# A change to a kernel

A Trainium2 kernel in raw Bass. Each change is traced through the code before it is run; then its result is given, and at the end why.

## The inputs

From the reference program:

~~~python
kernel_name = 'mk_conv_attn_hybrid_d2_conv_nhwc768_r4_fec9df'
~~~

The reference program's inputs, by name, type and shape:

~~~text
x: float32 [4, 16, 16, 192]
L0_conv_gate_w: float32 [8, 192]
L0_conv_fc1_w: float32 [8, 512, 192]
L0_conv_fc1_b: float32 [8, 512]
L0_conv_fc2_w: float32 [8, 192, 512]
L0_conv_fc2_b: float32 [8, 192]
L0_conv_w1_w: float32 [512, 192]
L0_conv_w1_b: float32 [512]
L0_conv_w3_w: float32 [512, 192]
L0_conv_w3_b: float32 [512]
L0_conv_w2_w: float32 [192, 512]
L0_conv_w2_b: float32 [192]
L1_attn_w_qkv: float32 [576, 192]
L1_attn_w_out: float32 [192, 192]
L1_attn_b_out: float32 [192]
L1_ffn_w_gate: float32 [192, 16]
L1_ffn_expert_bias: float32 [16]
L1_ffn_wg: float32 [16, 192, 384]
L1_ffn_wu: float32 [16, 192, 384]
L1_ffn_wd: float32 [16, 384, 192]
L1_ffn_swg: float32 [192, 384]
L1_ffn_swu: float32 [192, 384]
L1_ffn_swd: float32 [384, 192]
~~~

## The kernel

This version passes the check below. Parts that the changes do not touch are left out, as marked.

~~~python
from contextlib import ExitStack
import numpy as np
import concourse.bass as bass
from concourse import mybir
ALU = mybir.AluOpType
ACT = mybir.ActivationFunctionType
AXX = mybir.AxisListType.X
F32 = mybir.dt.float32
F32R = mybir.dt.float32r
I32 = mybir.dt.int32
U32 = mybir.dt.uint32
P = 128
IMAGES, TOKENS_IMG = 4, 256
T = IMAGES * TOKENS_IMG
NT = T // P
C = 192
CH = 96
NCH = C // CH
# ... lines 19 to 22 left out
HC = HEADS // HPC
QKC = 2 * HC
HALF = T // 2
TOPK = 2
E0, I0 = 8, 512
E1, I1 = 16, 384
NB0 = TOPK * T // P + E0 - 1
NB1 = TOPK * T // P + E1 - 1
# ... lines 31 to 38 left out
C_SUBT = C_BLK + NB1 + 1
C_SUM = C_SUBT + NT * E1
C_LOW = C_SUM + HPC
C_ALL = C_LOW + 1
def constants():
    c = np.zeros((P, C_ALL), np.float32)
    n = np.arange(P)
    c[:, C_IDENT:C_IDENT + P] = np.eye(P)
    c[:, C_TRI:C_TRI + P] = n[:, None] < n[None, :]
    c[:, C_IOTA:C_IOTA + P] = n[None, :]
    g = np.arange(CH) // GROUP
    c[:CH, C_GAVG:C_GAVG + CH] = (g[:, None] == g[None, :]) / GROUP
    k = np.arange(TOKENS_IMG)
    c[:, C_MASK:C_MASK + TOKENS_IMG] = np.where(n[:, None] % 64 == k[None, :] % 64, 0.5, 1.0)
    k, j = np.arange(TOPK * NT) // NT, np.arange(TOPK * NT) % NT
    c[:, C_TOK1:C_TOK1 + TOPK * NT] = T * k[None, :] + NT * n[:, None] + j[None, :] + 1
    c[:, C_BLK:C_BLK + NB1 + 1] = P * np.arange(NB1 + 1)[None, :]
    e = np.arange(E1)
    c[:E1, C_SUBT:C_SUBT + NT * E1] = np.tile(e[:, None] < e[None, :], (1, NT))
# ... lines 58 to 60 left out
class Layer:
    def __init__(self, n, experts, blocks, inner, hid, sem):
        self.l, self.E, self.NB, self.I, self.IC, self.hid = n, experts, blocks, inner, inner // P, hid
# ... lines 64 to 78 left out
        self.slots_ps = sem(f"L{n}_slots_ps")
# ... lines 80 to 103 left out
def build(nc, d, out):
    with ExitStack() as ctx:
        def sb(name, shape, dt=F32):
            return ctx.enter_context(nc.sbuf_tensor(name, shape, dt))
        def sem(name):
            return ctx.enter_context(nc.semaphore(name))
        bank = ctx.enter_context(nc.psum_tensor("bank", [P, 8, 512], F32))
        ROW = (C, 2 * P)
        xn_rows = [nc.dram_tensor(f"xn_rows{l}", [T, ROW[l]], F32).ap() for l in range(2)]
        y_rows = [nc.dram_tensor(f"y_rows{l}", [TOPK * T, C], F32).ap() for l in range(2)]
        def by_tile(ap):
# ... lines 115 to 120 stand in the diff
        iota = const[:, C_IOTA:C_IOTA + P]
        gavg = const[0:CH, C_GAVG:C_GAVG + CH]
        mask = const[:, C_MASK:C_MASK + TOKENS_IMG]
        row1 = const[:, C_TOK1:C_TOK1 + TOPK * NT]
        blk_start = const[:, C_BLK:C_BLK + NB1 + 1]
        sum_row = const[:, C_SUM:C_SUM + HPC]
        minus_low = const[:, C_LOW:C_LOW + 1]
# ... lines 128 to 134 stand in the diff
        w13 = w_first[0:CH, o:o + NCH * 2 * I0].rearrange("p (k g i) -> p k g i", k=NCH, g=2)
        o += NCH * 2 * I0
        w2 = w_first[:, o:o + (I0 // P) * C].rearrange("p (i c) -> p i c", c=C)
        o += (I0 // P) * C
        hid0 = w_first[:, o:o + (I0 // P) * T].rearrange("p (i t) -> p i t", t=T)
        o += (I0 // P) * T
        x_t = w_first[0:CH, o:o + NCH * T].rearrange("p (k t) -> p k t", t=T)
        o += NCH * T
# ... lines 143 to 149 stand in the diff
        qkv_high = a
        assert o <= a
        a -= HC * C
        wo = w_first[:, a:a + HC * C].rearrange("p (k c) -> p k c", k=HC)
        a -= HC * TOKENS_IMG
        o_t = w_first[:, a:a + HC * TOKENS_IMG].rearrange("p (k t) -> p k t", k=HC)
        a -= 2 * TOKENS_IMG
        o_raw = w_first[:, a:a + 2 * TOKENS_IMG].rearrange("p (k t) -> p k t", k=2)
        behind = a_end - a
        a -= 3 * HC * T
        sb("before_attention", [P, a])
        q_parts = sb("q_parts", [P, HC, T], F32R)
# ... lines 162 to 173 stand in the diff
        EARLY = a // per_expert
        MIDDLE = (a + 3 * HC * T) // per_expert
        fc2_b = w_second[:, E0 * (I0 // P) * C:(E0 * (I0 // P) + E0) * C]
        w2_b = w_second[:, (E0 * (I0 // P) + E0) * C:(E0 * (I0 // P) + E0 + 1) * C]
        with nc.sbuf_tensor("scratch", [P, 4096], F32) as scratch:
            pass
        with nc.sbuf_tensor("xn_high", [P, NCH, T], F32R) as xn_high:
            with nc.sbuf_tensor("xn_low", [P, NCH, T], F32R) as xn_low:
                pass
        at_place = sb("at_place", [P, TOPK * NT, P], F32R)
        with nc.sbuf_tensor("w_parts_even", [P, 2 * I1], F32R) as w_parts_even:
# ... lines 185 to 189 left out
        def scratch_at(o, *dims):
            n = int(np.prod(dims))
# ... lines 192 to 195 left out
        xn_tok = sb("xn_tok", [P, NT, C])
        hid_room = sb("hid_room", [P, HALF])
        hid0 = [[hid0[:, ic, h * HALF:(h + 1) * HALF] for ic in range(I0 // P)] for h in range(2)]
        hid1 = [[hid_room[:], scratch[:, TABLES:TABLES + HALF], scratch[:, TABLES + HALF:TABLES + 2 * HALF]],
                [xn_tok[:].rearrange("p j c -> p (j c)")[:, ic * HALF:(ic + 1) * HALF] for ic in range(I1 // P)]]
        with nc.sbuf_tensor("w_parts_odd", [P, 2 * I1], F32R) as w_parts_odd:
            w_parts1 = [w_parts_even[:], w_parts_odd[:]]
        xn_t_room = sb("xn_t", [P, NCH, T])
        xn_t = xn_t_room[0:CH + 1]
# ... lines 205 to 212 left out
        gate_w = [sb("gate0", [CH, NCH, E0]), sb("gate1", [CH + 1, NCH, E1])]
# ... lines 214 to 216 left out
        logit = sb("logit", [P, NT, E1])
# ... lines 218 to 224 left out
        picked = sb("picked", [P, TOPK, NT, E1])
        SCAN_PAD = NT // 2
        scan = sb("scan", [P, 3, SCAN_PAD + NT, E1])
        before = sb("before", [P, NT + 1, E1])
        count_i = sb("count_i", [E1, 1], I32)
        count_i2 = sb("count_i2", [E1, 1], I32)
        padded = sb("padded", [E1, 1])
        padded_b = sb("padded_b", [E1, P])
        ended = sb("ended", [E1, NB1 + 1])
        blk_weights = sb("blk_weights", [1, 3, NB1 + 1], I32)
        at_rank = sb("at_rank", [P, TOPK, NT, E1])
# ... lines 236 to 255 left out
        y_back = [[y_back_at(w_first[:, o:o + TOPK * NT // 2 * C], NT // 2)
                   for o in (E0 * NCH * I0, E0 * NCH * I0 + NCH * 2 * I0 + (I0 // P) * (C + T))],
                  [y_back_at(w_first[:, o:o + TOPK * NT // 4 * C], NT // 4)
# ... lines 259 to 267 left out
        e1 = [w_first[:, o:o + 4 * TOKENS_IMG].rearrange("p (a b) -> p a b", a=4)
              for o in (0, 4 * TOKENS_IMG)] + [scratch_at(2048, 4, TOKENS_IMG)]
        LATE = -(-2 * 4 * TOKENS_IMG // per_expert)
        p2_t = [scratch_at(3072, 4, TOKENS_IMG),
                xn_t_room[:, 0, :].rearrange("p (a b) -> p a b", a=4),
                g_room[:].rearrange("p a (b c) -> p (a b) c", b=2)]
        s_const, s_gate0, s_sh0, s_fc1, s_fc2 = (sem(n) for n in (
            "const_loaded", "gate0_loaded", "shared0_loaded", "fc1_loaded", "fc2_loaded"))
        s_attw, s_gate1, s_sh1, s_w1a, s_w1b = (sem(n) for n in (
            "out_w_loaded", "gate1_loaded", "shared1_loaded", "gate_up_loaded", "down_loaded"))
# ... lines 278 to 283 stand in the diff
        act_c, dve_c, pool_c = sem("act_own"), sem("dve_own"), sem("pool_own")
        chan_ready, dev_ready = sem("chan_stats_ready"), sem("chan_dev_ready")
        gmean_ps, gvar_ps = sem("group_mean_in_psum"), sem("group_var_in_psum")
        var_ready, std_ready = sem("var_ready"), sem("std_ready")
        xn_t_ready = sem("xn_t_ready")
        tp_ps = sem("norm_transposed_in_psum")
        tp_out = sem("norm_transposes_copied")
        xn_stored = sem("xn_rows_stored")
        xn_tok_ready = sem("xn_tok_ready")
        layers = []
        for l, (E, NB, I) in enumerate(((E0, NB0, I0), (E1, NB1, I1))):
            layers.append(Layer(l, E, NB, I, (hid0, hid1)[l], sem))
        L0, L1 = layers
# ... lines 297 to 319 left out
        N_CHUNKS = N_HEADS // HPC
        PAIRS_CHUNK = HPC // 2
        VALUES, SUMS, SPREAD, PROJECT = 1, 2, 3, 4
        def chunk_at(p, lag):
            c = (p - lag + 1) // PAIRS_CHUNK - 1
            return None if (p - lag + 1) % PAIRS_CHUNK or c < 0 or c >= N_CHUNKS else c
        def image_at(p):
            c = chunk_at(p, PROJECT)
# ... lines 328 to 334 stand in the diff
                ["best0", "best1", "top2", 0, "pads", 1, "ended", "expert", "blocks", "places", 2, "slots", 3, "weights", 4, "diag0", 5,
                 "diag1", 6, 7]),
            1: ([(0, 1), (1, 0), "count", (1, 1), "rank", (2, 0), (2, 1), "expert", (3, 0), "slots", (3, 1), (4, 0),
                 (4, 1), (5, 0), (5, 1), "first rows", "out0", "out1"],
                ["best0", "best1", "top2", "pads", 0, "ended", "blocks", "places", "expert", 1, "slots", 2, 3,
                 "weights", 4, 5]),
        }
        SUM_BANKS = ((0, 3, 4, 5, 6, 7, 3, 4), (2, 3, 4, 0, 5, 6, 7, 1))
# ... lines 343 to 349 left out
        def bc(ap, axis, shape):
            return ap.unsqueeze(axis).to_broadcast(shape)
        block = ctx.enter_context(nc.Block())
        def bring_back(eng, L, k):
# ... lines 354 to 356 left out
            for q in range(parts):
                eng.dma_start(y_back[L.l][q][:, k], by_partition(y_rows[L.l][k * T:(k + 1) * T])
                              [:, q * NT // parts:(q + 1) * NT // parts]).then_inc(L.y_in[q], 16)
        def load_expert(eng, e):
            eng.dma_start(gate_up[:, e, 0], d["gate_up"][:, e]).then_inc(s_w1a, 16)
            eng.dma_start(gate_up[0:REST, e, 1], d["gate_up_rest"][:, e]).then_inc(s_w1a, 16)
        def store_rows(eng):
            eng.dma_start(by_partition(xn_rows[1])[:, :, 0:C], xn_tok[:]).then_inc(xn_stored, 16)
            eng.dma_start(by_partition(xn_rows[1])[:, :, C:], xn_tok[:, :, P:]).then_inc(xn_stored, 16)
        @block.sync
        def _(sp):
            for k in range(NCH):
                sp.dma_start(x_t[:, k], d["x_t"][:, k]).then_inc(s_x[k], 16)
            sp.dma_start(const[:, 0:C_TRI], d["const"][:, 0:C_TRI]).then_inc(s_const, 16)
            sp.dma_start(gate_w[0][:], d["gate0"]).then_inc(s_gate0, 16)
            sp.dma_start(w13, d["w13"]).then_inc(s_w13, 16)
            sp.dma_start(b13[:], d["b13"]).then_inc(s_w13, 16)
            sp.dma_start(const[:, C_TRI:], d["const"][:, C_TRI:]).then_inc(s_tables, 16)
            sp.dma_start(w2, d["w2"]).then_inc(s_sh0, 16)
            sp.dma_start(x_tok[:], by_tile(d["x"])).then_inc(x_tok_in, 16)
            sp.dma_start(w2_b, d["w2_b"]).then_inc(x_tok_in, 16)
            sp.dma_start(fc1[0:CH], d["fc1"]).then_inc(s_fc1, 16)
            sp.dma_start(fc1[CH:CH + 1, :, 1, :], d["fc1_b"]).then_inc(s_fc1, 16)
            sp.dma_start(fc2, d["fc2"]).then_inc(s_fc2, 16)
# ... lines 381 to 388 stand in the diff
            sp.dma_start(sh1d[:], d["sh1d"]).then_inc(s_sh1, 16)
            bring_back(sp, L0, 0)
            for s in L0.y_in[0:2]:
                sp.wait_ge(s, 16 * TOPK)
            sp.dma_start(wo, d["wo"]).then_inc(s_attw, 16)
            for e in range(LATE, EARLY):
                load_expert(sp, e)
            sp.wait_ge(x_biased, 1)
            sp.dma_start(w_second[:], d["down"]).then_inc(s_w1b, 16)
            sp.wait_ge(sc_ps, N_PAIRS)
            for e in range(EARLY, MIDDLE):
                load_expert(sp, e)
            sp.wait_ge(att_t_ps, N_PAIRS - 1)
            for e in range(LATE):
                load_expert(sp, e)
            sp.wait_ge(proj_ps, IMAGES)
            for e in range(MIDDLE, E1):
                load_expert(sp, e)
            bring_back(sp, L1, 0)
            for q in range(4):
                t = slice(q * NT // 4, (q + 1) * NT // 4)
                sp.wait_ge(L1.sum_ready, len(OWN[1]) + q + 1 if q < 3 else NT)
                sp.wait_ge(L1.own_sums, TOPK * min(q + 1, len(OWN[1])))
                sp.dma_start(by_tile(out)[:, t], x_tok[:, t]).then_inc(out_done, 16)
            sp.wait_ge(out_done, 16 * 4)
        def pool_blocks(pool, L):
            pool.wait_ge(L.slots_ready, 1)
            pool.wait_ge(xn_stored, (16, 48)[L.l])
            def gather(b):
                pool.indirect_dma_start(
                    rows[b % 2][:, 0:ROW[L.l]], None, xn_rows[L.l],
                    bass.IndirectOffsetOnAxis(slot_tok[:, b:b + 1].bitcast(U32), 0),
                    bounds_check=T - 1, oob_is_err=False).then_inc(L.rows_in[b % 2], 16)
            def scatter(b):
                pool.wait_ge(L.y_ready, b + 1)
                pool.indirect_dma_start(
                    y_rows[L.l], bass.IndirectOffsetOnAxis(slot_row[:, b:b + 1].bitcast(U32), 0), y[b % 2][:], None,
                    bounds_check=TOPK * T - 1, oob_is_err=False).then_inc(L.scattered[b % 2], 16)
# ... lines 427 to 437 left out
        def _(pool):
            fills = [(ones[:], 1.0), (rows[0][:], 0.0), (rows[1][:], 0.0),
                     (xn_t[CH:CH + 1, 1, :], 1.0), (rows_t[CH:CH + 1, 1, :], 1.0),
                     (v_tok[:, :, :, D:HG], 0.0), (v_tok[:, :, :, D:D + 1], 1.0),
                     (before[:, 0, :], 0.0), (scan[:], 0.0)]
            for n, (ap, v) in enumerate(fills):
                nc.gpsimd.memset(ap, v).then_inc(pool_c, 1)
                pool.wait_ge(pool_c, n + 1)
            nc.gpsimd.tensor_copy(rows_low[REST:], rows[0][REST:, 0:P]).then_inc(pool_c, 1)
            pool.wait_ge(pool_c, len(fills) + 1)
            pool.sem_inc(filled, 1)
            pool.wait_ge(x_tok_in, 32)
            nc.gpsimd.tensor_tensor(x_tok[:], x_tok[:], bc(w2_b, 1, [P, NT, C]), ALU.add).then_inc(x_biased, 1)
            pool_blocks(pool, L0)
            for c in range(N_CHUNKS):
# ... lines 453 to 455 left out
                nc.gpsimd.tensor_copy(o_inv_wide.rearrange("p a g d -> p (a g) d"),
                                      bc(o_inv[:].rearrange("p a g -> p (a g)"), 2, [P, 2 * HPC, HG])
                                      ).then_inc(wide_ready, 1)
            pool_blocks(pool, L1)
        def tp_bank(which, n):
            return 6 + n % 2 if which == 0 else (1, 2, 6, 7)[n] if which == 1 else (1, 2, 0, 7)[n]
        def act_norm_transposes(act, which, pairs):
            for n in pairs:
                act.wait_ge(tp_ps, which * (NT // 2) + n + 1)
                src = bank[:, tp_bank(which, n), :]
# ... lines 466 to 475 stand in the diff
            nc.scalar.sqrt(tiles, tiles).then_inc(std_ready, 1)
        def act_shared(act, L, s):
            ic = s % L.IC
            act.wait_ge(L.sh_a_ps, s + 1)
            if s >= 2:
                act.wait_ge(L.sh_h_ready, s - 1)
            if L.l == 0:
                ins = nc.scalar.activation(g_sh[s % 2][:], bank[:, 4 + s % 2, :], ACT.Gelu,
# ... lines 484 to 487 left out
        def act_rows(act, L, b):
            act.wait_ge(L.rows_t_ps, b + 1)
            if L.l:
                nc.scalar.copy(rows_t1, bank[:, 0, 0:P])
                nc.scalar.copy(rows_high, bank[:, 0, P:2 * P]).then_inc(L.rows_t_ready, 1)
                return
            nc.scalar.copy(rows_t[0:CH], bank[0:CH, 0, 0:NCH * P].rearrange("p (k t) -> p k t", k=NCH)
# ... lines 495 to 503 left out
        def rest_of(start):
            return w_first[0:REST, 2 * I1:][:, 0:(E1 - 1) * per_expert + 2 * I1][:, bass.ds(start, 2 * I1)]
        def act_part(act, L, b, u):
# ... lines 507 to 509 left out
            nc.scalar.copy(w_parts1[u][0:REST], rest_of(start)).then_inc(L.part_high, 1)
        def act_blocks_last(act, L):
            act.wait_ge(L.expert_ready, len(L.sizes))
            act.wait_ge(s_w1a, 32 * E1)
            act.wait_ge(L.slots_ps, 1)
# ... lines 515 to 522 left out
                for u in range(2):
                    b = i * 2 + (u + 1)
                    act_block(act, L, b)
                    act_rows(act, L, b + 1)
                    act_part(act, L, b + 2, 1 - u)
            for b in (L.NB - 2, L.NB - 1):
                act_block(act, L, b)
                act_rows(act, L, b + 1)
# ... lines 531 to 538 stand in the diff
                    act_block(act, L, b)
                    act_rows(act, L, b + 1)
        @block.scalar
        def _(act):
            act.wait_ge(var_ready, 1)
            nc.scalar.sqrt(grp_rstd[:], grp_rstd[:]).then_inc(std_ready, 1)
            for s in range(2 * L0.IC):
                act_shared(act, L0, s)
                if s == 0:
                    act_norm_transposes(act, 0, range(NT // 2))
                if s == 3:
                    act.wait_ge(L0.gap_ready, 1)
                    nc.scalar.activation(gap_e[:], gap[:], ACT.Exp).then_inc(L0.gap_exp, 1)
# ... lines 552 to 557 stand in the diff
            act_std(act, 1, 1)
            for n in range(2 * QKC):
                c, half = n % QKC, n // QKC
                if n == SECOND_HALF:
                    act_norm_transposes(act, 1, (2, 3))
                act.wait_ge(qk_ps, n + 1)
                if c < HC:
                    if n >= 2:
                        act.wait_ge(parts_ready, n - 1)
                    ins = nc.scalar.copy(q_high[n % 2][:].bitcast(F32R), bank[:, n % 6, :])
                else:
                    ins = nc.scalar.mul(k_high[:, c - HC, half * HALF:(half + 1) * HALF], bank[:, n % 6, :],
# ... lines 570 to 586 left out
            def out_copy(c):
# ... lines 588 to 590 left out
                nc.scalar.copy(o_raw[:, c % 2, :], bank[:, 6, 0:TOKENS_IMG]).then_inc(o_raw_ready, 1)
            def value_copy(n):
                act.wait_ge(v_ps, n + 1)
                nc.scalar.copy(v_tok[:, 2 * n:2 * n + 2, :, 0:D].rearrange("p j h d -> p (j h) d"),
                               bank[:, 6 + n % 2, 0:2 * C].rearrange("p (m d) -> p m d", d=D)).then_inc(v_out, 1)
            act.wait_ge(filled, 1)
# ... lines 597 to 603 left out
            for p in STEPS:
# ... lines 605 to 608 left out
                if chunk_at(p, VALUES) is not None:
# ... lines 610 to 625 left out
        def _(dve):
# ... lines 627 to 638 left out
            go(v.tensor_tensor(chan_dev[:], chan_mv[:, :, 0], grp_mean[:], ALU.subtract))
# ... lines 640 to 646 left out
            for img in range(IMAGES):
                for k in range(NCH):
                    n = k * IMAGES + img
                    span = slice(img * TOKENS_IMG, (img + 1) * TOKENS_IMG)
                    v.tensor_scalar(xn_t[0:CH, k, span], x_t[:, k, span], grp_mean[:, n:n + 1],
                                    grp_rstd[:, n:n + 1], ALU.subtract, ALU.mult).then_inc(xn_t_ready, 1)
            def route(L, stage):
                E, NBP = L.E, L.NB + 1
                if stage in ("best0", "best1"):
                    half = int(stage[-1])
                    tiles = range(half * NT // 2, (half + 1) * NT // 2)
                    dve.wait_ge(L.logits_ps, half + 1)
# ... lines 659 to 661 left out
                    dve.wait_ge(L.logits_read, half + 1)
# ... lines 663 to 667 left out
                elif stage == "top2":
                    v.tensor_tensor(gap[:], top8[:, :, 1], top8[:, :, 0], ALU.subtract).then_inc(L.gap_ready, 1)
# ... lines 670 to 672 left out
                    iota_e = bc(iota[:, 0:E], 1, [P, NT, E])
                    for k in range(TOPK):
                        step(v.tensor_tensor(picked[:, k, :, 0:E], iota_e,
                                             bc(choice[:, :, k], 2, [P, NT, E]), ALU.is_equal))
                    join()
                    dve.wait_ge(filled, 1)
                    go(v.tensor_tensor(scan[:, 0, SCAN_PAD:, 0:E], picked[:, 0, :, 0:E], picked[:, 1, :, 0:E], ALU.add))
                    for n, back in enumerate((1, 2, 4)):
                        dst = scan[:, n + 1, SCAN_PAD:, 0:E] if n < 2 else before[:, 1:, 0:E]
                        ins = v.tensor_tensor(dst, scan[:, n, SCAN_PAD:, 0:E],
# ... lines 683 to 686 left out
                elif stage == "weights":
# ... lines 688 to 691 left out
                elif stage in ("diag0", "diag1"):
                    k = int(stage[-1])
                    dve.wait_ge(L.slots_ps, 1)
                    for j in range(NT):
                        v.tensor_scalar(diag_w[:, k * NT + j, :], ident, weight[:, k, j:j + 1], None, ALU.mult
                                        ).then_inc(L.diag_ready, 1)
                elif stage == "pads":
# ... lines 699 to 705 left out
                elif stage == "ended":
# ... lines 707 to 711 left out
                    go(v.tensor_tensor(at_rank[:, :, :, 0:E], picked[:, :, :, 0:E], bc(rank, 1, [P, TOPK, NT, E]),
# ... lines 713 to 719 left out
                elif stage == "expert":
                    dve.wait_ge(L.expert_ps, 1)
                    for g, size in enumerate(L.sizes):
                        v.tensor_scalar(blk_weights[:, g, 0:NBP], bank[0:1, 3, 264:264 + NBP], float(E - 1),
                                        float(size), ALU.min, ALU.mult).then_inc(L.expert_ready, 1)
                elif stage == "blocks":
                    n = TOPK * NT
                    go(v.tensor_tensor(eq_blk[:, :, 0:NBP], bc(iota[:, 0:NBP], 1, [P, n, NBP]),
                                       bc(slot_f[:, 1, :], 2, [P, n, NBP]), ALU.is_equal))
                    v.tensor_tensor(in_blk[:, :, 0:NBP], eq_blk[:, :, 0:NBP], bc(row1, 2, [P, n, NBP]), ALU.mult
                                    ).then_inc(L.in_blk_ready, 1)
                elif stage == "places":
                    n = TOPK * NT
                    for m in range(0, n, n // 4):
                        m = slice(m, m + n // 4)
                        v.tensor_tensor(at_place[:, m], bc(iota, 1, [P, n // 4, P]),
                                        bc(slot_f[:, 0, m], 2, [P, n // 4, P]), ALU.is_equal
                                        ).then_inc(L.at_place_ready, 1)
                elif stage == "slots":
                    dve.wait_ge(L.slots_ps, 1)
                    row = bank[:, 6, 0:NBP]
                    go(v.tensor_scalar(empty[:, 0:NBP], row, 0.0, float(EMPTY_ROW + 1), ALU.is_equal, ALU.mult))
                    go(v.scalar_tensor_tensor(slot_row[:, 0:NBP], row, -1.0, empty[:, 0:NBP], ALU.add, ALU.add))
                    v.tensor_scalar(slot_tok[:, 0:NBP], slot_row[:, 0:NBP], EMPTY_ROW | (T - 1), None,
                                    ALU.bitwise_and).then_inc(L.slots_ready, 1)
            def shared(L, s):
                half, ic = s // L.IC, s % L.IC
                dve.wait_ge(L.sh_c_ps, s + 1)
                dve.wait_ge(L.sh_g_ready, s + 1)
                if L.l and half:
                    dve.wait_ge(xn_stored, 48)
                    dve.wait_ge(tp_ps, NT // 2 * 3)
                dst = L.hid[half][ic]
                if L.l == 0:
                    ins = v.scalar_tensor_tensor(dst, bank[:, 1 + s % 2, :], b13[:, 1, ic:ic + 1],
                                                 g_sh[s % 2][:], ALU.add, ALU.mult)
                else:
                    ins = v.tensor_tensor(dst, bank[:, 1 + s % 2, :], g_sh[s % 2][:], ALU.mult)
# ... lines 758 to 763 left out
            def add_own(L, js):
                tiles = NT // len(y_back[L.l])
                dve.wait_ge(L.y_in[js[0] // tiles], 16 * TOPK)
                first = TOPK * OWN[L.l].index(js[0])
                for k in range(TOPK):
                    for i, j in enumerate(js):
                        if k == 0:
                            dve.wait_ge(L.sum_ready, sum_no(L, j))
                        else:
                            dve.wait_ge(L.own_sums, first + i + 1)
                        v.scalar_tensor_tensor(x_tok[:, j, :], y_back[L.l][j // tiles][:, k, j % tiles, :],
# ... lines 775 to 784 stand in the diff
                v.tensor_copy(hid_t[:, 0:L.I], bank[:, 7, 0:L.I]).then_inc(L.hid_t_ready, 1)
            def product(L, b):
                dve.wait_ge(L.up_ps, b + 1)
                dve.wait_ge(L.gate_act, b + 1)
                v.tensor_tensor(act_h[:, 0:I1], bank[:, 6, 0:I1], act_g[:], ALU.mult).then_inc(L.hid_ready, 1)
            def result(L, b, u, turn):
                if L.l == 0:
                    at = dve.value_load(blk_weights[0:1, 2, bass.ds(b, 1)], min_val=0, max_val=(E0 - 1) * C)
# ... lines 793 to 800 left out
            def part_low(L, b, u, start):
                dve.wait_ge(L.part_high, b + 1)
                v.tensor_tensor(w_parts1[u][REST:], rest_of(start), w_parts1[u][0:REST].bitcast(F32), ALU.subtract
                                ).then_inc(L.part_low, 1)
            def rows_low_part(L, b):
                dve.wait_ge(L.rows_t_ready, b + 1)
                v.tensor_tensor(rows_low[0:REST], bank[0:REST, 0, P:2 * P], rows_high[0:REST].bitcast(F32), ALU.subtract
# ... lines 808 to 817 left out
            def blocks_last(L):
                dve.wait_ge(L.expert_ready, len(L.sizes))
                dve.wait_ge(s_w1a, 32 * E1)
# ... lines 821 to 854 left out
            def ln_stats(half):
                tiles = range(half * NT // 2, (half + 1) * NT // 2)
# ... lines 857 to 862 left out
                t = slice(tiles[0], tiles[-1] + 1)
                v.tensor_scalar(tok_rstd[:, t], tok_mv[:, t, 1], 1e-5, None, ALU.add).then_inc(var_ready, 1)
            def ln_rows(which, half):
                tiles = range(half * NT // 2, (half + 1) * NT // 2)
                t = slice(tiles[0], tiles[-1] + 1)
                dve.wait_ge(std_ready, 2 * which + half)
                go(v.reciprocal(tok_rstd[:, t], tok_rstd[:, t]))
                for j in tiles:
                    v.tensor_scalar(xn_tok[:, j, :], x_tok[:, j, :], tok_mv[:, j, 0:1], tok_rstd[:, j:j + 1],
                                    ALU.subtract, ALU.mult).then_inc(xn_tok_ready, 1)
# ... lines 873 to 877 left out
            for s in plan[0][1]:
                stage(L0, s)
            blocks(L0)
            for j in OWN[0]:
                add_tile(L0, j)
            add_own(L0, OWN[0])
            for j in (0, 1):
                add_tile(L0, j)
            dve.wait_ge(L0.sum_ready, NT // 2)
            dve.wait_ge(L0.own_sums, TOPK * len(OWN[0]))
            ln_stats(0)
            ln_rows(1, 0)
            def xn_low_parts(pairs):
# ... lines 891 to 898 stand in the diff
                    xn_low_parts((0, 1))
            dve.wait_ge(L0.sum_ready, NT)
            ln_stats(1)
            ln_rows(1, 1)
            for n in range(2 * QKC):
                c, half = n % QKC, n // QKC
                if n == SECOND_HALF:
                    xn_low_parts((2, 3))
                span = slice(half * HALF, (half + 1) * HALF)
# ... lines 908 to 911 left out
                else:
                    ins = v.scalar_tensor_tensor(k_low[:, c - HC, span], bank[:, n % 6, :], D ** -0.5,
                                                 k_high[:, c - HC, span].bitcast(F32), ALU.mult, ALU.subtract)
# ... lines 915 to 948 left out
            for p in STEPS:
# ... lines 950 to 955 left out
                if chunk_at(p, SUMS) is not None:
# ... lines 957 to 959 left out
                if chunk_at(p, SPREAD) is not None:
# ... lines 961 to 963 left out
                if image_at(p) is not None:
# ... lines 965 to 978 left out
        def _(pe):
            def tile(j):
                return slice(j * P, (j + 1) * P)
            def route(L, stage):
                E, NBP = L.E, L.NB + 1
                if stage == "count":
                    pe.wait_ge(L.before_ready, 1)
                    pe.matmul(bank[0:E, 3, 256:257], before[:, NT, 0:E], ones[:, 0:1],
                              start=True, stop=True).then_inc(L.count_ps, 1)
                elif stage == "rank":
                    pe.wait_ge(L.pads_ready, 1)
                    pe.wait_ge(s_tables, 16)
                    pe.wait_ge(tp_out, NT // 2)
                    dst = bank[:, 7, 0:NT * E].rearrange("p (j e) -> p j e", e=E)
                    subt = const[0:E, C_SUBT:C_SUBT + NT * E1].rearrange("p (j e) -> p j e", e=E1)[:, :, 0:E]
                    pe.matmul(dst, tri, scan[:, 0, SCAN_PAD:, 0:E], start=True, stop=False)
                    pe.matmul(dst, ones[:], before[:, 0:NT, 0:E], start=False, stop=False)
                    pe.matmul(dst, padded_b[0:E, :], subt, start=False, stop=True)
                    pe.matmul(bank[0:E, 3, 260:261], subt[:, 0, :], padded[0:E, :], start=True, stop=False)
                    pe.matmul(bank[0:E, 3, 260:261], ident[0:E, 0:E], padded[0:E, :], start=False, stop=True
                              ).then_inc(L.rank_ps, 1)
                elif stage == "expert":
# ... lines 1001 to 1003 left out
                elif stage == "slots":
                    n = TOPK * NT
                    pe.wait_ge(L.in_blk_ready, 1)
                    dst = bank[:, 6, 0:NBP]
                    for m in range(n):
                        if m % (n // 4) == 0:
                            pe.wait_ge(L.at_place_ready, m // (n // 4) + 1)
                        ins = pe.matmul(dst, at_place[:, m, :], in_blk[:, m, 0:NBP],
                                        start=(m == 0), stop=(m == n - 1))
                    ins.then_inc(L.slots_ps, 1)
            def logits(L, j):
# ... lines 1015 to 1017 left out
                for k in range(NCH):
                    kr = rows_k if k == 1 else CH
                    ins = pe.matmul(bank[:, 3, j * L.E:(j + 1) * L.E], xn_t[0:kr, k, tile(j)],
# ... lines 1021 to 1023 left out
            def shared(L, s, g):
                half, ic = s // L.IC, s % L.IC
# ... lines 1026 to 1029 left out
                for k in range(NCH):
                    ins = pe.matmul(bank[:, bk + s % 2, :], w[:, k, g, ic * P:(ic + 1) * P],
                                    xn_t[0:CH, k, half * HALF:(half + 1) * HALF],
                                    start=(k == 0), stop=(k == NCH - 1))
                ins.then_inc(done, 1)
            def out_tile(L, j):
                w = w2 if L.l == 0 else sh1d[:]
                half = j // (NT // 2)
                pe.wait_ge(L.sh_h_ready, (half + 1) * L.IC)
# ... lines 1039 to 1049 left out
                for ic in range(L.IC):
                    ins = pe.matmul(sum_at(L, j), L.hid[half][ic][:, tile(j % (NT // 2))], w[:, ic, :],
# ... lines 1052 to 1062 left out
            def rows_transpose(L, b, u, n):
                pe.wait_ge(L.rows_in[u], (n + 1) * 16)
                n = P if L.l else CH
                for k in range(NCH):
                    ins = pe.transpose(bank[0:n, 0, tile(k)], rows[u][:, k * n:(k + 1) * n], ident)
                ins.then_inc(L.rows_t_ps, 1)
            def weights(L, b, g):
                tensor, size = (w_first, w_second)[g], L.sizes[g]
# ... lines 1071 to 1074 left out
            def first(L, b, w, u):
# ... lines 1076 to 1082 left out
                else:
# ... lines 1084 to 1087 left out
                    for g, done in enumerate((L.first_ps, L.up_ps)):
# ... lines 1089 to 1091 left out
            def hid_transpose(L, b):
                pe.wait_ge(L.hid_ready, b + 1)
                for ic in range(L.IC):
                    ins = pe.transpose(bank[:, 7, tile(ic)], act_h[:, tile(ic)], ident)
# ... lines 1096 to 1107 left out
            def blocks(L, w0):
# ... lines 1109 to 1114 left out
                else:
                    pe.wait_ge(s_w1a, 32 * E1)
# ... lines 1117 to 1147 left out
            pe.wait_ge(filled, 1)
            def stage(L, s):
# ... lines 1150 to 1155 left out
                elif s == "first rows":
                    rows_transpose(L, 0, 0, 0)
                elif s in ("out0", "out1", "out2"):
                    out_tile(L, int(s[-1]))
                elif s == "logits":
# ... lines 1161 to 1165 left out
                elif s == "rows":
                    for n in range(NT // 2):
                        if n >= 2:
                            pe.wait_ge(tp_out, n - 1)
                        for m in range(2):
                            for k in range(NCH):
                                ins = pe.transpose(bank[:, tp_bank(0, n), (m * NCH + k) * CH:(m * NCH + k + 1) * CH],
                                                   xn_t[0:CH, k, tile(2 * n + m)], ident[0:CH, 0:CH])
# ... lines 1174 to 1176 left out
            for s in plan[0][0]:
                stage(L0, s)
                if s == "first rows":
                    pe.wait_ge(L0.expert_ready, len(L0.sizes))
                    w0 = weights(L0, 0, 0)
            blocks(L0, w0)
            def norm_transposes(which, half):
                for n in (2 * half, 2 * half + 1):
# ... lines 1185 to 1192 stand in the diff
            for j in (0, 1, 4, 5):
                add_experts(L0, j)
            pe.wait_ge(L0.sum_ready, sum_no(L0, 1))
            out_tile(L0, 6)
            add_experts(L0, 6)
            norm_transposes(1, 0)
# ... lines 1199 to 1220 stand in the diff
                if p >= 2:
                    pe.wait_ge(e1_ready, p - 1)
                for qt in range(2):
                    q0 = img * TOKENS_IMG + qt * P
                    for part in (k_high, k_low):
                        for m in pair:
                            h = m % HEADS
                            r = slice(HG * (h % HPC), HG * (h % HPC + 1))
                            ins = pe.matmul(bank[:, m % 4, qt * 256:(qt + 1) * 256], q_parts[r, h // HPC, q0:q0 + P],
                                            part[r, h // HPC, img * TOKENS_IMG:(img + 1) * TOKENS_IMG],
                                            start=(part is k_high), stop=(part is k_low))
                ins.then_inc(sc_ps, 1)
            def values(n):
# ... lines 1234 to 1245 stand in the diff
            scores(1)
            for n in range(3):
                values(n)
            pe.wait_ge(parts_ready, 2 * QKC)
            scores(2)
            values(3)
            def att_transpose(p):
                pe.wait_ge(att_ready, p + 1)
                for m in range(2):
                    for kt in range(2):
                        for qt in range(2):
                            ins = pe.transpose(bank[:, 4 + m, (kt * 2 + qt) * P:(kt * 2 + qt + 1) * P],
                                               e1[p % 3][:, 2 * m + qt, tile(kt)], ident)
# ... lines 1259 to 1281 left out
            def spread_inverses(c):
# ... lines 1283 to 1285 left out
                elif c:
                    pe.wait_ge(o_ready, c)
                for qt in range(2):
                    ins = pe.transpose(bank[:, 7, tile(qt)], o_inv_wide[:, qt].rearrange("p g d -> p (g d)"), ident)
# ... lines 1290 to 1299 left out
            def chunk_stages(p):
# ... lines 1301 to 1303 left out
                for lag, stage_of in stages:
                    if chunk_at(p, lag) is not None:
                        stage_of(chunk_at(p, lag))
                if image_at(p) is not None:
                    project(image_at(p))
            def keep_busy(n):
                for _ in range(n):
                    pe.matmul(bank[:, 4, 0:TOKENS_IMG], ident, mask, start=True, stop=True)
            for p in range(N_PAIRS):
# ... lines 1313 to 1315 left out
                if chunk_at(p, VALUES) is None and image_at(p) is None:
# ... lines 1317 to 1327 left out
            pe.wait_ge(tp_out, NT + 2)
# ... lines 1329 to 1335 left out
            pe.wait_ge(tp_out, NT // 2 * 3)
# ... lines 1337 to 1348 left out
                    add_experts(L1, j)
_OUT = ((4, 16, 16, C), "float32")
def kernel(**inputs):
    import concourse.bacc as bacc
    from concourse.bass_utils import run_bass_kernel_spmd
    a = {k: np.asarray(v) for k, v in inputs.items()}
    def chunks(w):
        return w.reshape(NCH, CH, -1).transpose(1, 0, 2)
# ... lines 1357 to 1362 stand in the diff
    gate_up = np.stack([a["L1_ffn_wg"], a["L1_ffn_wu"]], 0)
    arrays = {
        "x": x,
        "x_t": chunks(x.T),
        "const": constants(),
        "gate0": chunks(a["L0_conv_gate_w"].T),
        "w13": np.stack([chunks(a["L0_conv_w1_w"].T), chunks(a["L0_conv_w3_w"].T)], 2),
        "b13": np.stack([a["L0_conv_w1_b"].reshape(-1, P).T, a["L0_conv_w3_b"].reshape(-1, P).T], 1),
        "w2": a["L0_conv_w2_w"].T.reshape(I0 // P, P, C).transpose(1, 0, 2),
        "fc2_b": np.broadcast_to(a["L0_conv_fc2_b"].reshape(1, -1), (P, E0 * C)),
        "w2_b": np.broadcast_to(a["L0_conv_w2_b"].reshape(1, C), (P, C)),
        "fc1": a["L0_conv_fc1_w"].transpose(2, 0, 1).reshape(NCH, CH, E0, I0).transpose(1, 2, 0, 3),
# ... lines 1375 to 1382 stand in the diff
        "gate_up": gate_up[:, :, :P].transpose(2, 1, 0, 3),
        "gate_up_rest": gate_up[:, :, P:].transpose(2, 1, 0, 3),
        "down": a["L1_ffn_wd"].reshape(E1, I1 // P, P, C).transpose(2, 0, 1, 3).reshape(P, -1),
        "sh1": np.stack([chunks(a["L1_ffn_swg"]), chunks(a["L1_ffn_swu"])], 2),
        "sh1d": a["L1_ffn_swd"].reshape(I1 // P, P, C).transpose(1, 0, 2),
    }
    arrays = {k: np.ascontiguousarray(v) for k, v in arrays.items()}
    nc = bacc.Bacc("TRN2", target_bir_lowering=False, num_devices=1)
    d = {k: nc.dram_tensor(f"in_{k}", v.shape, mybir.dt.from_np(v.dtype), kind="ExternalInput").ap()
         for k, v in arrays.items()}
    out = nc.dram_tensor("out_0", (T, C), F32, kind="ExternalOutput").ap()
    build(nc, d, out)
    r = run_bass_kernel_spmd(nc, [{f"in_{k}": v for k, v in arrays.items()}], core_ids=[0])
    return r.results[0]["out_0"].reshape(_OUT[0])
~~~

## The check

Each version is built for the chip and then run in the instruction-level simulator with its race detector on. The run must end, and the outputs must be finite and agree with the reference within bounds. A version can fail by a data race, a semaphore race, a deadlock, NaN or inf, wrong values, a read of memory that it has not written, or a refusal by the build. The simulator fills memory that was never written with NaN and refuses most reads of bytes that still belong to an earlier tile.

## Change 1, to the kernel above

~~~diff
--- before.py
+++ after.py
@@ -115,6 +115,7 @@
             return ap.rearrange("(j p) c -> p j c", p=P)
         def by_partition(ap):
             return ap.rearrange("(p j) c -> p j c", j=NT)
+        REST = C - P
         const = sb("const", [P, C_ALL])
         ident = const[:, C_IDENT:C_IDENT + P]
         tri = const[:, C_TRI:C_TRI + P]
@@ -128,7 +129,6 @@
         ones = sb("ones", [P, P])
         with nc.sbuf_tensor("w_first", [P, E1 * NCH * 2 * I1], F32) as w_first:
             pass
-        REST = C - P
         gate_up = w_first[:].rearrange("p (e k i) -> p e k i", e=E1, k=2)
         fc1 = w_first[0:CH + 1, 0:E0 * NCH * I0].rearrange("p (e k i) -> p e k i", e=E0, k=NCH)
         o = E0 * NCH * I0
@@ -143,7 +143,7 @@
         a_end = E1 * NCH * 2 * I1
         a = a_end - (NCH * QKC * P + NCH * C)
         qkv_size = a_end - a
-        wqkv = w_first[0:CH, a:a_end]
+        wqkv = w_first[:, a:a_end]
         a -= NT * HEADS * HG
         v_tok = w_first[:, a:a + NT * HEADS * HG].rearrange("p (j h d) -> p j h d", j=NT, h=HEADS)
         a -= qkv_size
@@ -162,12 +162,13 @@
         k_high = sb("k_high", [P, HC, T], F32R)
         k_low = sb("k_low", [P, HC, T], F32R)
         sb("behind_scores", [P, qkv_high - (a_end - behind)])
-        w_high = sb("w_high", [P, qkv_size], F32R)[0:CH]
+        w_high = sb("w_high", [P, qkv_size], F32R)
         sb("v_room", [P, a_end - qkv_high - 2 * qkv_size])
-        w_low = sb("w_low", [P, qkv_size], F32R)[0:CH]
-        def w_parts(k, c, m):
-            o = NCH * QKC * P + k * C if c is None else (k * QKC + c) * P
-            return w_high[:, o:o + m], w_low[:, o:o + m]
+        w_low = sb("w_low", [P, qkv_size], F32R)
+        QKV = QKC * P + C
+        def w_parts(c):
+            o, m = (QKC * P, C) if c is None else (c * P, P)
+            return w_high[:, o:o + m], w_low[:, o:o + m], w_high[:, QKV + o:QKV + o + m]
         w_second = sb("w_second", [P, E1 * (I1 // P) * C])
         fc2 = w_second[:, 0:E0 * (I0 // P) * C]
         per_expert = NCH * 2 * I1
@@ -278,6 +279,7 @@
         s_x = [sem(f"x_loaded_chunk{k}") for k in range(NCH)]
         s_qkvw, w_high_ready, w_low_ready, xn_low_ready = (
             sem("qkv_w_loaded"), sem("qkv_w_high_ready"), sem("qkv_w_low_ready"), sem("xn_low_ready"))
+        low_zeros, xn_rest_ready = sem("xn_low_zeros"), sem("xn_rest_ready")
         s_w13, s_tables = sem("w13_loaded"), sem("tables_loaded")
         filled = sem("fills_done")
         x_tok_in, s_fc2b, x_biased = sem("x_tok_loaded"), sem("fc2_bias_loaded"), sem("x_biased")
@@ -328,7 +330,7 @@
             return c // HC if c is not None and c % HC == HC - 1 else None
         STEPS = range(N_PAIRS + PROJECT)
         SUMS_AT = TOKENS_IMG
-        PASSES = ((0, 0), (1, 0), (0, 1))
+        PASSES = ((0, 0, 0), (1, 0, 0), (0, 1, 0), (2, 0, 1), (2, 1, 1))
         plan = {
             0: (["logits", (0, 0), (0, 1), "rows", (1, 0), "count", (1, 1), "rank", (2, 0), "expert", (2, 1), (3, 0),
                  (3, 1), "slots", (4, 0), (4, 1), (5, 0), (5, 1), (6, 0), (6, 1), "first rows", (7, 0), (7, 1)],
@@ -381,8 +383,7 @@
             sp.dma_start(fc2_b, d["fc2_b"]).then_inc(s_fc2b, 16)
             sp.wait_ge(tp_out, NT // 2)
             sp.dma_start(by_partition(xn_rows[0]), xn_tok[:]).then_inc(xn_stored, 16)
-            sp.dma_start(wqkv[:, 0:NCH * QKC * P], d["wqk"].rearrange("p k c m -> p (k c m)")).then_inc(s_qkvw, 16)
-            sp.dma_start(wqkv[:, NCH * QKC * P:], d["wv"].rearrange("p k c -> p (k c)")).then_inc(s_qkvw, 16)
+            sp.dma_start(wqkv, d["wqkv"]).then_inc(s_qkvw, 16)
             sp.dma_start(gate_w[1][0:CH], d["gate1"]).then_inc(s_gate1, 16)
             sp.dma_start(gate_w[1][CH:CH + 1, 1, :], d["bias1"]).then_inc(s_gate1, 16)
             sp.dma_start(sh1[:], d["sh1"]).then_inc(s_sh1, 16)
@@ -466,10 +467,17 @@
                 if which == 0:
                     ins = nc.scalar.copy(xn_tok[:, 2 * n:2 * n + 2, :],
                                          src[:, 0:2 * C].rearrange("p (j c) -> p j c", c=C))
+                elif which == 1:
+                    ins = nc.scalar.copy(xn_high[:, 0, 2 * n * P:(2 * n + 2) * P], src[:, 0:2 * P])
                 else:
-                    ins = nc.scalar.copy((xn_high if which == 1 else xn_t)[0:CH, :, 2 * n * P:(2 * n + 2) * P],
+                    ins = nc.scalar.copy(xn_t[0:CH, :, 2 * n * P:(2 * n + 2) * P],
                                          src[0:CH].rearrange("p (k t) -> p k t", k=NCH))
                 ins.then_inc(tp_out, 1)
+            if which == 1:
+                for n in pairs:
+                    for r in (0, REST):
+                        nc.scalar.copy(xn_high[r:r + REST, 1, 2 * n * P:(2 * n + 2) * P],
+                                       bank[0:REST, tp_bank(which, n), 2 * P:]).then_inc(xn_rest_ready, 1)
         def act_std(act, which, half):
             act.wait_ge(var_ready, 2 * which + half)
             tiles = tok_rstd[:, half * NT // 2:(half + 1) * NT // 2]
@@ -531,8 +539,9 @@
         def act_blocks(act, L):
             act_block(act, L, 0)
             act_rows(act, L, 1)
-            act.wait_ge(s_qkvw, 32)
-            nc.scalar.copy(w_high, wqkv).then_inc(w_high_ready, 1)
+            act.wait_ge(s_qkvw, 16)
+            nc.scalar.copy(w_high[:, 0:QKV], wqkv[:, 0:QKV]).then_inc(w_high_ready, 1)
+            nc.scalar.copy(w_high[0:REST, QKV:], wqkv[0:REST, QKV:]).then_inc(w_high_ready, 1)
             with act.Fori(0, (L.NB - 1) // 2) as i:
                 for u in range(2):
                     b = i * 2 + (u + 1)
@@ -552,6 +561,10 @@
                 if s == 6:
                     act_rows(act, L0, 0)
             act_blocks(act, L0)
+            act.wait_ge(filled, 1)
+            act.wait_ge(L0.slots_ps, 1)
+            nc.scalar.copy(xn_low[REST:, 1, :].rearrange("p (a b) -> p a b", b=E1),
+                           bc(before[REST:, 0, :], 1, [P - REST, T // E1, E1])).then_inc(low_zeros, 1)
             bring_back(act, L0, 1)
             act_std(act, 1, 0)
             act_norm_transposes(act, 1, (0, 1))
@@ -775,10 +788,15 @@
                                                weight[:, k, j:j + 1], x_tok[:, j, :], ALU.mult, ALU.add
                                                ).then_inc(L.own_sums, 1)
             def w_low_parts():
-                dve.wait_ge(w_high_ready, 1)
-                for q in range(4):
-                    q = slice(q * qkv_size // 4, (q + 1) * qkv_size // 4)
+                for q in range(2):
+                    dve.wait_ge(w_high_ready, 1)
+                    q = slice(q * QKV // 2, (q + 1) * QKV // 2)
                     v.tensor_tensor(w_low[:, q], wqkv[:, q], w_high[:, q].bitcast(F32), ALU.subtract
+                                    ).then_inc(w_low_ready, 1)
+                for q in range(2):
+                    dve.wait_ge(w_high_ready, 2)
+                    q = slice(QKV + q * QKV // 2, QKV + (q + 1) * QKV // 2)
+                    v.tensor_tensor(w_high[REST:, q], wqkv[0:REST, q], w_high[0:REST, q].bitcast(F32), ALU.subtract
                                     ).then_inc(w_low_ready, 1)
             def hid_copy(L, b):
                 dve.wait_ge(L.hid_t_ps, b + 1)
@@ -891,8 +909,13 @@
                 for n in pairs:
                     dve.wait_ge(tp_out, NT // 2 + n + 1)
                     t = slice(2 * n * P, (2 * n + 2) * P)
-                    v.tensor_tensor(xn_low[0:CH, :, t], bank[0:CH, tp_bank(1, n), :].rearrange("p (k t) -> p k t", k=NCH),
-                                    xn_high[0:CH, :, t].bitcast(F32), ALU.subtract).then_inc(xn_low_ready, 1)
+                    v.tensor_tensor(xn_low[:, 0, t], bank[:, tp_bank(1, n), 0:2 * P], xn_high[:, 0, t].bitcast(F32),
+                                    ALU.subtract).then_inc(xn_low_ready, 1)
+                for n in pairs:
+                    dve.wait_ge(xn_rest_ready, 2 * n + 1)
+                    t = slice(2 * n * P, (2 * n + 2) * P)
+                    v.tensor_tensor(xn_low[0:REST, 1, t], bank[0:REST, tp_bank(1, n), 2 * P:],
+                                    xn_high[0:REST, 1, t].bitcast(F32), ALU.subtract).then_inc(xn_low_ready, 1)
             for j in range(NT // 2, NT):
                 add_tile(L0, j)
                 if j == NT - 2:
@@ -1185,8 +1208,14 @@
                     pe.wait_ge(xn_tok_ready, (which - 1) * NT + 2 * (n + 1))
                     for k in range(NCH):
                         for m in range(2):
-                            ins = pe.transpose(bank[0:CH, tp_bank(which, n), (k * 2 + m) * P:(k * 2 + m + 1) * P],
-                                               xn_tok[:, 2 * n + m, k * CH:(k + 1) * CH], ident)
+                            dst = bank[:, tp_bank(which, n), (k * 2 + m) * P:(k * 2 + m + 1) * P]
+                            row = xn_tok[:, 2 * n + m, :]
+                            if which == 2:
+                                ins = pe.transpose(dst[0:CH], row[:, k * CH:(k + 1) * CH], ident)
+                            elif k == 0:
+                                ins = pe.transpose(dst, row[:, 0:P], ident)
+                            else:
+                                ins = pe.transpose(dst[0:REST], row[:, P:], ident)
                     ins.then_inc(tp_ps, 1)
             for j in range(6):
                 out_tile(L0, j)
@@ -1199,22 +1228,26 @@
             pe.wait_ge(L0.sum_ready, sum_no(L0, 2))
             out_tile(L0, 7)
             add_experts(L0, 7)
-            pe.wait_ge(xn_low_ready, 2)
+            pe.wait_ge(low_zeros, 1)
             pe.wait_ge(w_low_ready, 4)
             for n in range(2 * QKC):
                 c, half = n % QKC, n // QKC
                 if n == SECOND_HALF:
                     norm_transposes(1, 1)
                     pe.wait_ge(L0.sum_ready, NT)
-                if n == QKC:
-                    pe.wait_ge(xn_low_ready, 4)
+                if c == 0:
+                    pe.wait_ge(tp_out, NT // 2 + 2 * (half + 1))
                 if n >= 6:
                     pe.wait_ge(parts_ready, n - 5)
-                for k in range(NCH):
-                    w, x = w_parts(k, c, P), [a[0:CH, k, half * HALF:(half + 1) * HALF] for a in (xn_high, xn_low)]
-                    for g, h in PASSES:
-                        ins = pe.matmul(bank[:, n % 6, :], w[g], x[h], start=(k == 0 and (g, h) == PASSES[0]),
-                                        stop=(k == NCH - 1 and (g, h) == PASSES[-1]))
+                w = w_parts(c)
+                for i, (g, low, k) in enumerate(PASSES):
+                    if c == 0 and i == 2:
+                        pe.wait_ge(xn_low_ready, 4 * half + 2)
+                    if c == 0 and i == 3:
+                        pe.wait_ge(xn_rest_ready, 4 * half + 4)
+                        pe.wait_ge(xn_low_ready, 4 * half + 4)
+                    x = (xn_low if low else xn_high)[:, k, half * HALF:(half + 1) * HALF]
+                    ins = pe.matmul(bank[:, n % 6, :], w[g], x, start=(i == 0), stop=(i == len(PASSES) - 1))
                 ins.then_inc(qk_ps, 1)
             def scores(p):
                 pair, img = (2 * p, 2 * p + 1), 2 * p // HEADS
@@ -1234,12 +1267,11 @@
                 if n >= 2:
                     pe.wait_ge(v_out, n - 1)
                 for m in range(2):
-                    for k in range(NCH):
-                        w, x = w_parts(k, None, C), [a[0:CH, k, tile(2 * n + m)] for a in (xn_high, xn_low)]
-                        for g, h in PASSES:
-                            ins = pe.matmul(bank[:, 6 + n % 2, m * C:(m + 1) * C], x[h], w[g],
-                                            start=(k == 0 and (g, h) == PASSES[0]),
-                                            stop=(k == NCH - 1 and (g, h) == PASSES[-1]))
+                    w = w_parts(None)
+                    for i, (g, low, k) in enumerate(PASSES):
+                        x = (xn_low if low else xn_high)[:, k, tile(2 * n + m)]
+                        ins = pe.matmul(bank[:, 6 + n % 2, m * C:(m + 1) * C], x, w[g],
+                                        start=(i == 0), stop=(i == len(PASSES) - 1))
                 ins.then_inc(v_ps, 1)
             pe.wait_ge(parts_ready, QKC + 4)
             scores(0)
@@ -1357,6 +1389,7 @@
     x = a["x"].reshape(T, C)
     qkv = a["L1_attn_w_qkv"].reshape(3, HEADS, D, C)
     qk = np.stack([qkv[0:2], qkv[0:2]], 2)
+    wqkv = np.concatenate([qk.reshape(-1, C), a["L1_attn_w_qkv"][2 * C:]], 0).T
     wo = np.zeros((HC, HPC, HG, C), np.float32)
     wo[:, :, 0:D] = a["L1_attn_w_out"].T.reshape(HC, HPC, D, C)
     wo[0, 0, D] = a["L1_attn_b_out"]
@@ -1375,8 +1408,7 @@
         "fc1_b": a["L0_conv_fc1_b"].reshape(1, E0, I0),
         "fc2": a["L0_conv_fc2_w"].transpose(2, 0, 1).reshape(I0 // P, P, E0, C).transpose(1, 2, 0, 3)
         .reshape(P, -1),
-        "wqk": chunks(qk.reshape(-1, C).T).reshape(CH, NCH, QKC, P),
-        "wv": chunks(a["L1_attn_w_qkv"][2 * C:].T),
+        "wqkv": np.concatenate([wqkv[0:P], np.concatenate([wqkv[P:], wqkv[P:]], 0)], 1),
         "wo": wo.reshape(HC, P, C).transpose(1, 0, 2),
         "gate1": chunks(a["L1_ffn_w_gate"]),
         "bias1": a["L1_ffn_expert_bias"].reshape(1, E1),
~~~

### Trace

1. Hunks in order.
- REST (64) moves up. wqkv, w_high and w_low grow to 128 partitions, and QKV and a new `w_parts(c)` appear.
- Semaphores low_zeros and xn_rest_ready are added, and PASSES becomes five triples.
- One wqkv DMA replaces two (s_qkvw 16).
- Act: norm copies for `which == 1` are split into chunk 0 (128 rows) and rest (64 rows, stored twice). There are two w_high copies and a zero copy into `xn_low[REST:, 1, :]`.
- DVE: w_low_parts and xn_low_parts are recast.
- PE: transposes are 128+64, and the qk and values loops use five passes with new waits.
- Host: array wqkv replaces wqk and wv.

2. Host layout. `2*HEADS*2*D` rows fill QKC*P. The placements fit QKC = 6, giving QKV = 768+192 = 960 and qkv_size 1920. `wqkv` is (192, 960). Rows 0:128 form the left half, and rows 128:192 stacked twice form the right, so the array is (128, 1920). The SBUF view is [128, 1920], and the shapes agree.

3. Arithmetic of the passes. w[0] is high 0:128, w[1] is its low part, and w[2] is `w_high[:, QKV+o:...]`. In w[2], rows 0:64 are the high rest (Act copy). Rows 64:128 are `wqkv[0:REST] - w_high[0:REST]`, the low rest. Against xn_high chunk 1, whose rows hold the rest twice, (2,0,1) gives high·high + low·high. Against xn_low chunk 1, low rest above and zeros below, (2,1,1) gives high·low. With the first three passes this is the former set of three products over 192 channels.

4. Is every byte read written? w_high columns 0:960 are written on all rows. Columns 960:1920 are written on rows 0:64 by Act and 64:128 by DVE. w_low is read only in 0:960. `before[:, 0, :]` is filled with 0.0 by the pool and scans write `before[:, 1:, ...]`. The source bc is [64, 64, 16] and the target is 1024 = 64*16. `act.wait_ge(filled, 1)` covers the fill. No unwritten operand appears.

5. In-place question: w_low begins at qkv_high + 1920 + v_room (3072), which is exactly wqkv's place. DVE writes w_low columns 0:960 while Act's second copy reads wqkv 960:1920, which is disjoint. Act's first copy has completed by `w_high_ready` 1. The later DVE pieces read wqkv 960: after `w_high_ready` 2, and nobody writes there. w_low_ready reaches 2+2 = 4, matching PE's wait.

6. New partitions 96:128 of wqkv and w_high. Among the named w_first users near them are v_tok (between them), y_back of layer 0 (8192..9728 and 15104..16640), x_t up to 17152 and wo up to 17664. w_high starts at 17664. Views in the left-out lines cannot be judged; of the printed ones `gate_up` covers it, and its loads there (experts from MIDDLE on) wait for `proj_ps`.

7. Zero copy placement. xn_low chunk 1 is scratch words 3072..4096. What lives there in layer 0? Probably the block tables, read by the slots matmuls, end below it, since `hid1` takes 2 * HALF words of scratch from TABLES on; `act.wait_ge(L0.slots_ps, 1)` follows their last matmul. at_place ends at 2048. diag_w is read by PE after slots, but its definition is left out. The former code already wrote part of this range before the last add_experts had all run, and a 2048-word diag_w cannot fit above word 2048 without crossing that part. Later printed users (p2_t[0], hid1) belong to attention and layer 1. DVE now writes only rows 0:64 of chunk 1, so the zeros stay.

8. Transposes. For n=0 in bank 1, k=0 writes cols 0:256 on 128 rows and k=1 writes cols 256:512 on rows 0:64. Act copies `src[:, 0:2 * P]`, and rest copies read `bank[0:REST, ..., 2 * P:]`, both 256 wide. Operands starting at row 64 with 64 rows are whole quadrants. DVE's two inputs both start at partition 0 in every new subtract. These forms look legal.

9. Counts. xn_low_ready goes 2, 4 in the first half and 6, 8 in the second; PE waits 4*half+2 and 4*half+4. xn_rest_ready goes 4, then 8; PE waits 4 and 8. DVE waits 2n+1 = 1, 3, 5, 7: the r=0 copy for that n. tp_out still gains one per n, and PE waits 6 then 8. Each semaphore has one incrementing engine.

10. Early start of qk. n=0 writes bank 0 after tp_out 6. Has DVE left bank 0 (tile 0)? tp_out 6 needs the transposes, which wait on xn_tok_ready 4. That follows ln_rows(1, 0) after sum_ready NT//2, so yes. n=1 goes to bank 1 and n=2 to bank 2. Before them, at n=0 i=3, PE has waited xn_rest_ready 4 and xn_low_ready 4, so every reader of those banks is done. Bank 4 at n=4 against add_tile(7) depends on SECOND_HALF, not printed, and the removed wait did not cover tile 7 either. Banks 6 and 7 are rewritten by values only after the n=6 waits of 8.

11. Deadlock? Act issues both k0 copies, then the rest copies, needing only tp_ps. DVE reaches xn_low_parts((0, 1)) after add_tile(6), and PE issued add_experts(L0, 6) before qk. In the second half PE transposes at SECOND_HALF, and Act and DVE handle the pairs at the same n, before n=6. s_qkvw gets 16 and the printed wait is 16. No cycle.

12. Bank sharing of readers. DVE waits `xn_rest_ready` ≥ 1 and reads bank 1 rows 0:64, while Act's next copy (r = 64) reads the same bytes. DVE's k0 read of bank 1 is likewise unordered with Act's rest copies. The Trainium skill's PSUM page counts read against read on one bank × quadrant as a collision on silicon. Memory contents are not in conflict here, since both sides only read. Whether the simulator's detector flags two readers is not established by the text. This is the one exposed place.

13. Reuse after values. PE's last reads of xn_low come in values(3), as before, and e1 and p2_t writers keep their former waits. The row range widens, but the ordering does not change.

14. Weighing: arithmetic, counts, coverage and liveness all close. The riskiest new access is the zero copy into scratch, closed by `act.wait_ge(L0.slots_ps, 1)`. The remaining doubt is the reader-reader overlap in banks 1, 2, 6 and 7, which would surface as a bank conflict if the detector counts reads. The forecast is a pass, with that conflict as the main alternative.

Verdict before the run: it passes the check (chance of passing: 70 in 100).

### Result

The version failed with a data race.

~~~text
PsumBankConflict: PSUM bank conflict (core 0): Activation READ(bank) and the earlier DVE READ(bank) both use PSUM bank 1, partitions 0-31, and nothing orders them: the earlier instruction is DVE instruction #183 and engine Activation is only synchronized with DVE instructions through #179.
Prior Instruction I-1549 : DVE TensorTensor wait:S[norm_transposes_copied]>=5 out=[dt.float32r@xn_low_set:[[2048, 128], [1, 256]]] in=[dt.float32@bank_set+512:[[4096, 128], [1, 256]], dt.float32@xn_high_set:[[2048, 128], [1, 256]]] op=AluOpType.subtract  update:S[xn_low_ready]++1
Current Instruction I-717 : ACT TensorCopy out=[dt.float32r@xn_high_set+1024:[[2048, 64], [1, 256]]] in=[dt.float32@bank_set+768:[[4096, 64], [1, 256]]]  update:S[xn_rest_ready]++1
~~~

## Trying a fix

Step 12 found this. I-1549 is DVE's k0 read (`bank_set+512`, n = 0), I-717 Act's first rest copy (`bank_set+768`), both bank 1. Act must await each pair's `xn_low_ready` count; DVE's rest read must await both copies, the same slip.

~~~diff
--- before.py
+++ after.py
@@ -476,4 +476,5 @@
             if which == 1:
                 for n in pairs:
+                    act.wait_ge(xn_low_ready, n + 1 + 2 * (n // 2))
                     for r in (0, REST):
                         nc.scalar.copy(xn_high[r:r + REST, 1, 2 * n * P:(2 * n + 2) * P],
@@ -913,5 +914,5 @@
                                     ALU.subtract).then_inc(xn_low_ready, 1)
                 for n in pairs:
-                    dve.wait_ge(xn_rest_ready, 2 * n + 1)
+                    dve.wait_ge(xn_rest_ready, 2 * n + 2)
                     t = slice(2 * n * P, (2 * n + 2) * P)
                     v.tensor_tensor(xn_low[0:REST, 1, t], bank[0:REST, tp_bank(1, n), 2 * P:],
~~~

Each bank is now read in turn: Act k0, DVE k0, both Act rest copies, DVE rest. Act waits for 1, 2, 5 and 6, the k0 increments; DVE for 2, 4, 6 and 8. DVE's k0 reads need only `tp_out`, so no cycle closes, and no space is added. What remains is a later fault hidden by this one, such as an overlay in a left-out line. Chance of passing: 84 in 100.

The patched version passed the check.

The run reported no conflict with the order Act k0, DVE k0, Act's two rest copies, DVE rest in each bank; nothing was run on a chip. The patch cures the fault, and all of change 1 stays. It gives up the overlap of Act's rest copies with DVE's reads of the same bank (reads of different banks may still overlap), and Act now waits for DVE before leaving the norm copies. The two edits ran only together, so the `2 * n + 2` wait is not proven alone.

## Why change 1 failed

The deciding rule is in the message and on the Trainium skill's PSUM page: two engines may not use one bank × quadrant at once, reads against reads included and whatever the columns. That page measured `PSUM_COLLISION`, status 1004 and mostly wrong data for overlapping Act and DVE reads, so a chip run would be harmed if they overlap. Before the change, one Act copy read all 512 columns of the bank, on 96 partitions, before raising `tp_out`, and DVE's read waited for that.

The trace in hindsight. Step 12 found the pair, then let it go with "Memory contents are not in conflict here, since both sides only read" and "Whether the simulator's detector flags two readers is not established by the text". The first does not make the pair safe: by the page that the step had just cited, colliding reads mostly return wrong data although neither side writes. The second left open what the run settled: the detector reports two unordered readers of one bank, and the result counts that as a data race. Step 14 then weighed a certain missing order as a mere doubt.

Step 12's other pair, DVE's rest subtract after `xn_rest_ready` 1 against the r = 64 copy, was also unordered, though no run reported it. In the patched version DVE waits for both copies.

Step 7 took diag_w as 2048 words, which follows from the printed `diag_w[:, k * NT + j, :]` and the width of `ident`, but where diag_w and the block tables lie is not printed. Its "Probably the block tables" stayed a guess, and step 14's "closed by `act.wait_ge(L0.slots_ps, 1)`" claimed more than the printed code shows. The recounted semaphore values in step 9 and the w_low offset in step 5 hold.

To carry over. When one PSUM read is split into several and the semaphore is raised before the last of them, check that the other engine's read of that bank × quadrant is ordered with every piece. Two engines' reads of one PSUM bank × quadrant with no order between them conflict even in disjoint columns.
